# A change to a kernel

A Trainium2 kernel in Tile. Each change is traced through the code before it is run; then its result is given, and at the end why.

## The inputs

From the reference program:

~~~python
kernel_name = 'mk_conv_seq_d2_conv_nchw64_00641c'
def setup_inputs(seed: int = 0):
    np.random.seed(seed)
    _w = jnp.asarray
    def _rec_inputs():
        import jax
        import jax.numpy as jnp
        _gk = jax.random.key(seed)
        x = -0.0005207 + 1.001 * jax.random.normal(jax.random.fold_in(_gk, 1), (8, 64, 64, 64), jnp.float32)
        return x
    x = _rec_inputs()
    def _L0_conv_setup():
        import jax, jax.numpy as jnp
        import numpy as np
        B, C, H, W = (8, 64, 64, 64)
        C8 = C // 8
        key = jax.random.key(seed)
        ks = jax.random.split(key, 4)
        x = jax.random.normal(ks[0], (B, C, H, W), dtype=jnp.float32)
        Wf = jax.random.normal(ks[1], (C8, C), dtype=jnp.float32) * (1.0 / np.sqrt(C))
        Wg = jax.random.normal(ks[2], (C8, C), dtype=jnp.float32) * (1.0 / np.sqrt(C))
        Wh = jax.random.normal(ks[3], (C, C), dtype=jnp.float32) * (1.0 / np.sqrt(C))
        bf = jnp.zeros((C8,), dtype=jnp.float32)
        bg = jnp.zeros((C8,), dtype=jnp.float32)
        bh = jnp.zeros((C,), dtype=jnp.float32)
        return {'x': x, 'Wf': Wf, 'bf': bf, 'Wg': Wg, 'bg': bg, 'Wh': Wh, 'bh': bh}
    _L0_conv_all = _L0_conv_setup()
    _L0_conv_in = {k: v for k, v in _L0_conv_all.items() if k in ('Wf', 'bf', 'Wg', 'bg', 'Wh', 'bh', )}
    del _L0_conv_all
    def _L1_conv_setup():
        import jax, jax.numpy as jnp
        import numpy as np
        GROUPS = 8
        EPS = 1e-05
        def group_norm(x, gamma, beta):
            b, c, h, w = x.shape
            xg = x.reshape(b, GROUPS, c // GROUPS, h, w)
            mu = jnp.mean(xg, axis=(2, 3, 4), keepdims=True)
            var = jnp.mean((xg - mu) ** 2, axis=(2, 3, 4), keepdims=True)
            xn = ((xg - mu) * jax.lax.rsqrt(var + EPS)).reshape(b, c, h, w)
            return xn * gamma[None, :, None, None] + beta[None, :, None, None]
        key = jax.random.key(seed)
        ks = jax.random.split(key, 4)
        b, c, h, w = (4, 64, 64, 64)
        x = jax.random.normal(ks[0], (b, c, h, w), dtype=jnp.float32)
        gamma = jnp.ones((c,), dtype=jnp.float32)
        beta = jnp.zeros((c,), dtype=jnp.float32)
        w_qkv = jax.random.normal(ks[1], (3 * c, c), dtype=jnp.float32) * (1.0 / np.sqrt(c))
        b_qkv = jnp.zeros((3 * c,), dtype=jnp.float32)
        w_proj = jax.random.normal(ks[2], (c, c), dtype=jnp.float32) * (1.0 / np.sqrt(c))
        b_proj = jnp.zeros((c,), dtype=jnp.float32)
        return {'x': x, 'gamma': gamma, 'beta': beta, 'w_qkv': w_qkv, 'b_qkv': b_qkv, 'w_proj': w_proj, 'b_proj': b_proj}
    _L1_conv_all = _L1_conv_setup()
    _L1_conv_in = {k: v for k, v in _L1_conv_all.items() if k in ('gamma', 'beta', 'w_qkv', 'b_qkv', 'w_proj', 'b_proj', )}
    del _L1_conv_all
    return {
        "x": x,
        "L0_conv_Wf": _L0_conv_in["Wf"],
        "L0_conv_bf": _L0_conv_in["bf"],
        "L0_conv_Wg": _L0_conv_in["Wg"],
        "L0_conv_bg": _L0_conv_in["bg"],
        "L0_conv_Wh": _L0_conv_in["Wh"],
        "L0_conv_bh": _L0_conv_in["bh"],
        "L1_conv_gamma": _L1_conv_in["gamma"],
        "L1_conv_beta": _L1_conv_in["beta"],
        "L1_conv_w_qkv": _L1_conv_in["w_qkv"],
        "L1_conv_b_qkv": _L1_conv_in["b_qkv"],
        "L1_conv_w_proj": _L1_conv_in["w_proj"],
        "L1_conv_b_proj": _L1_conv_in["b_proj"],
    }
~~~

## The kernel

This version passes the check below.

~~~python
from contextlib import ExitStack
import concourse.bass as bass
import concourse.tile as tile
from concourse import mybir
from concourse.bass import ds, ts
from concourse.masks import make_identity
from concourse._compat import with_exitstack
F32 = mybir.dt.float32
I32 = mybir.dt.int32
AF = mybir.ActivationFunctionType
ALU = mybir.AluOpType
AX = mybir.AxisListType
PSUM = bass.MemoryType.PSUM
GROUPS = 8
EPS = 1e-5
CW = 512
P = 128
SUM_MIN = 1e-10
SUM_MAX = 1e18
def column(src):
    return src.rearrange("(c o) -> c o", o=1)
@with_exitstack
def kernel_body(
    ctx: ExitStack,
    tc: tile.TileContext,
    x: bass.AP,
    WfT: bass.AP,
    bf: bass.AP,
    WgT: bass.AP,
    bg: bass.AP,
    WhT: bass.AP,
    bh: bass.AP,
    gamma: bass.AP,
    beta: bass.AP,
    WqkvT: bass.AP,
    bqkv: bass.AP,
    WpT: bass.AP,
    bp: bass.AP,
    out: bass.AP,
):
    nc = tc.nc
    args = (x, WfT, bf, WgT, bg, WhT, bh, gamma, beta, WqkvT, bqkv, WpT, bp, out)
    flag = ctx.enter_context(tc.tile_pool(name="flag", bufs=1))
    n_bad = flag.tile([1, 1], I32, name="n_bad")
    fast_path(tc, n_bad, *args)
    reg = nc.values_load(n_bad[0:1, 0:1], min_val=0, max_val=P)
    with tc.If(reg > 0):
        general_path(tc, *args)
@with_exitstack
def fast_path(
    ctx, tc, n_bad, x, WfT, bf, WgT, bg, WhT, bh, gamma, beta, WqkvT, bqkv, WpT, bp, out
):
    nc = tc.nc
    B, C, N = x.shape
    C8 = WfT.shape[1]
    NH = N // 2
    NC = NH // CW
    NT = NH // P
    TPC = CW // P
    GS = C // GROUPS
    const = ctx.enter_context(tc.tile_pool(name="const", bufs=1))
    xpool = ctx.enter_context(tc.tile_pool(name="xpool", bufs=4))
    proj = ctx.enter_context(tc.tile_pool(name="proj", bufs=2))
    ppool = ctx.enter_context(tc.tile_pool(name="ppool", bufs=8))
    work = ctx.enter_context(tc.tile_pool(name="work", bufs=2))
    small = ctx.enter_context(tc.tile_pool(name="small", bufs=2))
    ps_s = ctx.enter_context(tc.tile_pool(name="ps_s", bufs=3, space=PSUM))
    ps_a = ctx.enter_context(tc.tile_pool(name="ps_a", bufs=2, space=PSUM))
    x_tiles = {}
    def load_x(b):
        t = xpool.tile([P, NH], F32, tag="x", name=f"x_{b}")
        for k in range(2):
            for h in range(2):
                nc.sync.dma_start(
                    t[ts(h, C), ts(k, NH // 2)], x[b, :, ds(h * NH + k * (NH // 2), NH // 2)]
                )
        x_tiles[b] = t
    def both(name, src):
        t = const.tile([P, 1], F32, name=name)
        for h in range(2):
            nc.gpsimd.dma_start(t[ts(h, C), :], column(src))
        return t
    def zeros(name):
        t = const.tile([P, P], F32, name=name)
        nc.vector.memset(t, 0.0)
        return t
    def diagonal(name, src):
        t = zeros(name)
        for h in range(2):
            nc.gpsimd.dma_start(t[ts(h, C), ts(h, C)], src)
        return t
    load_x(0)
    wf, wg = zeros("wf"), zeros("wg")
    fb = const.tile([P, 1], F32, name="fb")
    gb = const.tile([P, 1], F32, name="gb")
    nc.vector.memset(fb, 0.0)
    nc.vector.memset(gb, 0.0)
    for h in range(2):
        for p in range(2):
            r = 2 * h + p
            nc.sync.dma_start(wf[ts(h, C), ds(32 * r, C8)], WfT)
            nc.sync.dma_start(wg[ts(p, C), ds(32 * r, C8)], WgT)
            nc.scalar.dma_start(fb[ds(32 * r, C8), :], column(bf))
            nc.scalar.dma_start(gb[ds(32 * r, C8), :], column(bg))
    wh = diagonal("wh", WhT)
    hb = both("hb", bh)
    load_x(1)
    ident = const.tile([P, P], F32, name="ident")
    make_identity(nc, ident)
    ones = const.tile([P, C], F32, name="ones")
    nc.vector.memset(ones, 1.0)
    gavg = const.tile([P, 2, GROUPS, GS], F32, name="gavg")
    nc.gpsimd.memset(gavg, 0.5 / GS)
    for h in range(2):
        for half in range(2):
            rows = gavg[ts(half, C), h, :, :]
            nc.gpsimd.affine_select(
                out=rows, in_=rows, compare_op=ALU.is_ge, fill=0.0,
                base=0, pattern=[[-GS, GROUPS], [0, GS]], channel_multiplier=1,
            )
            nc.gpsimd.affine_select(
                out=rows, in_=rows, compare_op=ALU.is_ge, fill=0.0,
                base=GS - 1, pattern=[[GS, GROUPS], [0, GS]], channel_multiplier=-1,
            )
    gavg = gavg.rearrange("p h g s -> p (h g s)")
    stash = const.tile([P, CW], F32, name="stash")
    def layer1_constants():
        wq = diagonal("wq", WqkvT[:, 0:C])
        wk = const.tile([P, 2, C], F32, name="wk")
        for p in range(2):
            for h in range(2):
                nc.gpsimd.dma_start(wk[ts(p, C), h, :], WqkvT[:, C : 2 * C])
        wp = diagonal("wp", WpT)
        wv = const.tile([C, C], F32, name="wv")
        nc.gpsimd.dma_start(wv, WqkvT[:, 2 * C : 3 * C])
        qb = both("qb", bqkv[0:C])
        kb = both("kb", bqkv[C : 2 * C])
        vb = both("vb", bqkv[2 * C : 3 * C])
        pb = both("pb", bp)
        gam = both("gam", gamma)
        bet = both("bet", beta)
        t0 = ps_s.tile([P, 2, CW], F32, tag="s", name="c_ps0")
        nc.tensor.transpose(t0[:C, 0, 0:C], wv, ident[0:C, 0:C])
        wvt = const.tile([C, 2, C], F32, name="wvt")
        for h in range(2):
            nc.vector.tensor_copy(wvt[:, h, :], t0[:C, 0, 0:C])
        t1 = ps_s.tile([P, 2, CW], F32, tag="s", name="c_ps1")
        nc.tensor.matmul(
            t1[:, 0, 0:C], wvt.rearrange("m h c -> m (h c)"), wp[0:C, 0:C], start=True, stop=True
        )
        wvp = zeros("wvp")
        for h in range(2):
            nc.vector.tensor_copy(wvp[ts(h, C), ts(h, C)], t1[ts(h, C), 0, 0:C])
        t2 = ps_s.tile([P, 2, CW], F32, tag="s", name="c_ps2")
        nc.tensor.matmul(t2[:, 0, 0:1], wvp, bet, start=True, stop=False)
        nc.tensor.matmul(t2[:, 0, 0:1], wp, vb, start=False, stop=True)
        nc.tensor.matmul(t2[:, 1, 0:1], wq, bet, start=True, stop=True)
        pbe = const.tile([P, 1], F32, name="pbe")
        nc.vector.tensor_add(pbe, t2[:, 0, 0:1], pb)
        qbe = const.tile([P, 1], F32, name="qbe")
        nc.vector.tensor_add(qbe, t2[:, 1, 0:1], qb)
        t3 = ps_s.tile([P, 2, CW], F32, tag="s", name="c_ps3")
        nc.tensor.matmul(
            t3[:, 0, 0:1], wk[0:C, :, :].rearrange("m h c -> m (h c)"), bet[0:C, :],
            start=True, stop=True,
        )
        kbe = const.tile([P, 1], F32, name="kbe")
        nc.vector.tensor_add(kbe, t3[:, 0, 0:1], kb)
        return wq, wk, gam, wvp, pbe, qbe, kbe
    def values(vt, src, w, c, name):
        ps = ps_s.tile([P, 2, CW], F32, tag="s", name=name)
        for t in range(TPC):
            nc.tensor.matmul(ps[:, 0, ts(t, P)], src[:, ts(t, P)], w, start=True, stop=True)
        nc.vector.tensor_copy(
            vt[:, :, ts(c, TPC), :],
            ps[:, 0, :].rearrange("k (t p c) -> k p t c", p=2, c=C),
        )
    class Attention:
        def __init__(self, index, b):
            self.index, self.b, self.name = index, b, f"l{self.kind}_{b}"
        def softmax_sums(self, esum, c):
            n = f"{self.name}_{c}"
            z = ps_s.tile([P, 2, CW], F32, tag="s", name=f"z_{n}")
            for h in range(2):
                nc.tensor.matmul(z[ts(h, C), 0, :], ones, esum[:, h, :], start=True, stop=True)
            zs = work.tile([P, CW], F32, tag="zs", name=f"zs_{n}")
            nc.scalar.copy(zs, z[:, 0, :])
            r = work.tile([P, CW], F32, tag="r", name=f"r_{n}")
            nc.vector.reciprocal(r, zs)
            for h in range(2):
                row = (self.index * NC + c) * 2 + h
                nc.sync.dma_start(stash[row : row + 1, :], r[h * C : h * C + 1, :])
            return r
        def finish(self, acc, esum, c):
            n = f"{self.name}_{c}"
            r = self.softmax_sums(esum, c)
            o = work.tile([P, CW], F32, tag="o", name=f"o_{n}")
            nc.vector.tensor_mul(o, acc, r)
            self.residual(o, c)
    class Layer0(Attention):
        kind = 0
        scale = 1.0
        def before(self):
            self.f = proj.tile([P, NH], F32, tag="f", name=f"f_{self.name}")
            self.g = proj.tile([P, NH], F32, tag="g", name=f"g_{self.name}")
            self.vt = proj.tile([P, 2, NT, C], F32, tag="vt", name=f"vt_{self.name}")
            yield from (lambda c=c: self.project(c) for c in range(NC))
        def project(self, c):
            xc = x_tiles[self.b][:, ts(c, CW)]
            ps = ps_s.tile([P, 2, CW], F32, tag="s", name=f"fg_{self.name}_{c}")
            nc.tensor.matmul(ps[:, 0, :], wf, xc, start=True, stop=True)
            nc.tensor.matmul(ps[:, 1, :], wg, xc, start=True, stop=True)
            nc.scalar.activation(self.f[:, ts(c, CW)], ps[:, 0, :], AF.Identity, bias=fb)
            nc.scalar.activation(self.g[:, ts(c, CW)], ps[:, 1, :], AF.Identity, bias=gb)
            values(self.vt, xc, wh, c, f"h_{self.name}_{c}")
        def scores(self, ps_ap, t, p, h, c):
            rows = ds(32 * (2 * h + p), C8)
            nc.tensor.matmul(
                ps_ap, self.g[rows, ts(t, P)], self.f[rows, ts(c, CW)], start=True, stop=True
            )
        def residual(self, o, c):
            xc = x_tiles[self.b][:, ts(c, CW)]
            nc.vector.scalar_tensor_tensor(xc, o, hb, xc, op0=ALU.add, op1=ALU.add)
    class Layer1(Attention):
        kind = 1
        scale = C**-0.5
        def before(self):
            self.q = proj.tile([P, NH], F32, tag="q", name=f"q_{self.name}")
            self.k = proj.tile([P, 2, NH], F32, tag="k", name=f"k_{self.name}")
            self.vt = proj.tile([P, 2, NT, C], F32, tag="vt", name=f"vt_{self.name}")
            yield self.statistics
            yield from (lambda c=c: self.project(c) for c in range(NC))
        def statistics(self):
            n = self.name
            xt = x_tiles[self.b]
            st = small.tile([P, NC, nc.vector.BN_STATS_DIM], F32, tag="st", name=f"st_{n}")
            for c in range(NC):
                nc.vector.bn_stats(st[:, c, :], xt[:, ts(c, CW)])
            mv = small.tile([P, nc.vector.BN_AGGR_DIM], F32, tag="mv", name=f"mv_{n}")
            nc.vector.bn_aggr(mv, st)
            ps = ps_s.tile([P, 2, CW], F32, tag="s", name=f"gn_{n}")
            nc.tensor.matmul(ps[:, 0, 0:1], gavg, mv[:, 0:1], start=True, stop=True)
            self.mu = small.tile([P, 1], F32, tag="mu", name=f"mu_{n}")
            nc.vector.tensor_copy(self.mu, ps[:, 0, 0:1])
            d = small.tile([P, 1], F32, tag="d", name=f"d_{n}")
            nc.vector.tensor_sub(d, mv[:, 0:1], self.mu)
            v = small.tile([P, 1], F32, tag="v", name=f"v_{n}")
            nc.vector.scalar_tensor_tensor(v, d, d, mv[:, 1:2], op0=ALU.mult, op1=ALU.add)
            nc.tensor.matmul(ps[:, 1, 0:1], gavg, v, start=True, stop=True)
            sd = small.tile([P, 1], F32, tag="sd", name=f"sd_{n}")
            nc.vector.tensor_scalar_add(sd, ps[:, 1, 0:1], EPS)
            nc.scalar.activation(sd, sd, AF.Sqrt)
            rs = small.tile([P, 1], F32, tag="rs", name=f"rs_{n}")
            nc.vector.reciprocal(rs, sd)
            self.a = small.tile([P, 1], F32, tag="a", name=f"a_{n}")
            nc.vector.tensor_mul(self.a, rs, gam)
        def project(self, c):
            n = f"{self.name}_{c}"
            xn = work.tile([P, CW], F32, tag="xn", name=f"xn_{n}")
            nc.vector.tensor_scalar(
                xn, x_tiles[self.b][:, ts(c, CW)], self.mu, self.a,
                op0=ALU.subtract, op1=ALU.mult,
            )
            ps = ps_s.tile([P, 2, CW], F32, tag="s", name=f"k_{n}")
            for p in range(2):
                nc.tensor.matmul(
                    ps[:, p, :], wk[ts(p, C), :, :].rearrange("m h c -> m (h c)"),
                    xn[ts(p, C), :], start=True, stop=True,
                )
            nc.scalar.activation(self.k[:, :, ts(c, CW)], ps, AF.Identity, bias=kbe)
            ps = ps_s.tile([P, 2, CW], F32, tag="s", name=f"q_{n}")
            nc.tensor.matmul(ps[:, 0, :], wq, xn, start=True, stop=True)
            nc.scalar.activation(self.q[:, ts(c, CW)], ps[:, 0, :], AF.Identity, bias=qbe)
            values(self.vt, xn, wvp, c, f"v_{n}")
        def scores(self, ps_ap, t, p, h, c):
            nc.tensor.matmul(
                ps_ap, self.k[ts(h, C), p, ts(t, P)], self.q[ts(h, C), ts(c, CW)],
                start=True, stop=True,
            )
        def residual(self, o, c):
            y = work.tile([P, CW], F32, tag="y", name=f"y_{self.name}_{c}")
            nc.vector.scalar_tensor_tensor(
                y, o, pbe, x_tiles[self.b][:, ts(c, CW)], op0=ALU.add, op1=ALU.add
            )
            for h in range(2):
                nc.sync.dma_start(out[self.b, :, ds(h * NH + c * CW, CW)], y[ts(h, C), :])
    def attend(at, units):
        nsteps = NC * NT
        spread = nsteps - NT // 2
        done = 0
        late = None
        ready = None
        acc = esum = None
        def weigh(c, t, es):
            nonlocal acc, esum, late
            if t == 0:
                acc = ps_a.tile([P, CW], F32, tag="a", name=f"acc_{at.name}_{c}")
                esum = work.tile([P, 2, CW], F32, tag="esum", name=f"esum_{at.name}_{c}")
            for p in range(2):
                for h in range(2):
                    nc.tensor.matmul(
                        acc[ts(h, C), :], at.vt[:, p, t, :], es[p][:, h, :],
                        start=(t == 0 and p == 0), stop=(t == NT - 1 and p == 1),
                    )
            if t == 0:
                nc.vector.tensor_add(esum, es[0], es[1])
            else:
                for p in range(2):
                    nc.vector.tensor_add(esum, esum, es[p])
            if t == NT - 1:
                late = lambda a=acc, e=esum: at.finish(a, e, c)
        for s in range(nsteps):
            c, t = divmod(s, NT)
            pss = []
            for p in range(2):
                ps = ps_s.tile([P, 2, CW], F32, tag="s", name=f"s_{at.name}_{s}_{p}")
                for h in range(2):
                    at.scores(ps[:, h, :], t, p, h, c)
                pss.append(ps)
            es = []
            for p in range(2):
                e = ppool.tile([P, 2, CW], F32, tag="e", name=f"e_{at.name}_{s}_{p}")
                nc.scalar.activation(e, pss[p], AF.Exp, scale=at.scale)
                es.append(e)
            if ready is not None:
                weigh(*ready)
            ready = (c, t, es)
            while done < len(units) and done * spread < len(units) * (s + 1):
                units[done]()
                done += 1
            if late is not None and t == 2:
                late()
                late = None
        weigh(*ready)
        late()
        for u in units[done:]:
            u()
    order = [(0, 0)]
    for b in range(1, B):
        order += [(0, b), (1, b - 1)]
    order.append((1, B - 1))
    seq = [(Layer0 if l == 0 else Layer1)(i, b) for i, (l, b) in enumerate(order)]
    for u in seq[0].before():
        u()
    wq, wk, gam, wvp, pbe, qbe, kbe = layer1_constants()
    for i, at in enumerate(seq):
        if i + 2 < len(seq) and seq[i + 2].kind == 0 and seq[i + 2].b not in x_tiles:
            load_x(seq[i + 2].b)
        nxt = list(seq[i + 1].before()) if i + 1 < len(seq) else []
        attend(at, nxt)
    ok = work.tile([P, CW], F32, tag="ok", name="ok")
    nc.vector.tensor_scalar(ok, stash, 1.0 / SUM_MAX, None, op0=ALU.is_ge)
    nc.vector.scalar_tensor_tensor(ok, stash, 1.0 / SUM_MIN, ok, op0=ALU.is_le, op1=ALU.mult)
    least = small.tile([P, 1], F32, tag="least", name="least")
    nc.vector.tensor_reduce(least, ok, axis=AX.X, op=ALU.min)
    bad = small.tile([P, 1], F32, tag="bad", name="bad")
    nc.vector.tensor_scalar(bad, least, -1.0, 1.0, op0=ALU.mult, op1=ALU.add)
    ps = ps_s.tile([P, 2, CW], F32, tag="s", name="bad_ps")
    nc.tensor.matmul(ps[0:1, 0, 0:1], bad, ones[:, 0:1], start=True, stop=True)
    nc.vector.tensor_copy(n_bad, ps[0:1, 0, 0:1])
@with_exitstack
def general_path(
    ctx, tc, x, WfT, bf, WgT, bg, WhT, bh, gamma, beta, WqkvT, bqkv, WpT, bp, out
):
    nc = tc.nc
    B, C, N = x.shape
    C8 = WfT.shape[1]
    NT = N // P
    NC = N // CW
    GS = C // GROUPS
    NR = 4
    NH = N // 2
    const = ctx.enter_context(tc.tile_pool(name="g_const", bufs=1))
    xpool = ctx.enter_context(tc.tile_pool(name="g_xpool", bufs=1))
    ppool = ctx.enter_context(tc.tile_pool(name="g_ppool", bufs=3))
    work = ctx.enter_context(tc.tile_pool(name="g_work", bufs=2))
    small = ctx.enter_context(tc.tile_pool(name="g_small", bufs=2))
    ps_s = ctx.enter_context(tc.tile_pool(name="g_ps_s", bufs=3, space=PSUM))
    ps_a = ctx.enter_context(tc.tile_pool(name="g_ps_a", bufs=2, space=PSUM))
    wf = const.tile([C, P], F32, name="wf")
    wg = const.tile([C, P], F32, name="wg")
    fb = const.tile([P, 1], F32, name="fb")
    gb = const.tile([P, 1], F32, name="gb")
    for t in (wf, wg, fb, gb):
        nc.vector.memset(t, 0.0)
    for r in range(NR):
        nc.gpsimd.affine_select(
            out=gb, in_=gb, compare_op=ALU.not_equal, fill=1.0,
            base=-(32 * r + C8), pattern=[[0, 1]], channel_multiplier=1,
        )
    for r in range(NR):
        nc.sync.dma_start(wf[:, ds(32 * r, C8)], WfT)
        nc.sync.dma_start(wg[:, ds(32 * r, C8)], WgT)
        nc.sync.dma_start(fb[ds(32 * r, C8), :], column(bf))
        nc.sync.dma_start(gb[ds(32 * r, C8), :], column(bg))
    wh = const.tile([C, C], F32, name="wh")
    nc.sync.dma_start(wh, WhT)
    wq = const.tile([C, P], F32, name="wq")
    wk = const.tile([C, P], F32, name="wk")
    wv = const.tile([C, C], F32, name="wv")
    wp = const.tile([C, C], F32, name="wp")
    qb = const.tile([P, 1], F32, name="qb")
    kb = const.tile([P, 1], F32, name="kb")
    vb = const.tile([C, 1], F32, name="vb")
    pb = const.tile([C, 1], F32, name="pb")
    hb = const.tile([C, 1], F32, name="hb")
    gam = const.tile([C, 1], F32, name="gam")
    bet = const.tile([C, 1], F32, name="bet")
    for r in range(2):
        nc.sync.dma_start(wq[:, ts(r, C)], WqkvT[:, 0:C])
        nc.sync.dma_start(wk[:, ts(r, C)], WqkvT[:, C : 2 * C])
        nc.sync.dma_start(qb[ts(r, C), :], column(bqkv[0:C]))
        nc.sync.dma_start(kb[ts(r, C), :], column(bqkv[C : 2 * C]))
    nc.sync.dma_start(wv, WqkvT[:, 2 * C : 3 * C])
    nc.sync.dma_start(wp, WpT)
    nc.sync.dma_start(vb, column(bqkv[2 * C : 3 * C]))
    nc.sync.dma_start(pb, column(bp))
    nc.sync.dma_start(hb, column(bh))
    nc.sync.dma_start(gam, column(gamma))
    nc.sync.dma_start(bet, column(beta))
    ident = const.tile([P, P], F32, name="ident")
    make_identity(nc, ident)
    gavg = const.tile([C, GROUPS, GS], F32, name="gavg")
    nc.gpsimd.memset(gavg, 1.0 / GS)
    nc.gpsimd.affine_select(
        out=gavg, in_=gavg, compare_op=ALU.is_ge, fill=0.0,
        base=0, pattern=[[-GS, GROUPS], [0, GS]], channel_multiplier=1,
    )
    nc.gpsimd.affine_select(
        out=gavg, in_=gavg, compare_op=ALU.is_ge, fill=0.0,
        base=GS - 1, pattern=[[GS, GROUPS], [0, GS]], channel_multiplier=-1,
    )
    gavg = gavg.rearrange("p g s -> p (g s)")
    pbe = const.tile([C, 1], F32, name="pbe")
    t0 = ps_s.tile([P, 2, CW], F32, tag="s", name="pbe_ps")
    nc.tensor.matmul(t0[:C, 0, 0:1], wp, vb, start=True, stop=True)
    nc.vector.tensor_add(pbe, t0[:C, 0, 0:1], pb)
    f_sb = const.tile([P, N], F32, name="f_sb")
    g_sb = const.tile([P, N // NR], F32, name="g_sb")
    q_sb = const.tile([C + 1, N], F32, name="q_sb")
    k_sb = const.tile([C + 1, N], F32, name="k_sb")
    q_hi = const.tile([P, N], F32, name="q_hi")
    k_hi = const.tile([P, NH], F32, name="k_hi")
    nc.gpsimd.memset(k_sb[C : C + 1, :], 1.0)
    vts = []
    for i in range(2):
        t = const.tile([P, NT, P], F32, name=f"vt_{i}")
        nc.gpsimd.memset(t[:, :, C:P], 1.0)
        vts.append(t)
    def values_t(vt, src, w, c, name):
        ps = ps_s.tile([P, 2, CW], F32, tag="s", name=name)
        for t in range(CW // P):
            nc.tensor.matmul(ps[:, 0, ts(t, C)], src[:, ts(t, P)], w, start=True, stop=True)
        nc.vector.tensor_copy(
            vt[:, ds(c * (CW // P), CW // P), 0:C],
            ps[:, 0, 0 : (CW // P) * C].rearrange("p (t c) -> p t c", c=C),
        )
    def shift_rows(mx, rows, name):
        negm = small.tile([P, NT], F32, tag="negm", name=f"negm_{name}")
        nc.vector.tensor_reduce(negm, mx, axis=AX.X, op=ALU.max, negate=True)
        ps = ps_s.tile([P, 2, CW], F32, tag="s", name=f"negm_ps_{name}")
        nc.tensor.transpose(ps[:NT, 0, 0:P], negm, ident)
        row = small.tile([NT, P], F32, tag="negr", name=f"negr_{name}")
        nc.vector.tensor_copy(row, ps[:NT, 0, 0:P])
        for r in rows:
            nc.sync.dma_start(r.rearrange("o (t p) -> o t p", p=P), row)
    def normalised(acc, name):
        rden = work.tile([C, CW], F32, tag="rden", name=f"rden_{name}")
        nc.vector.reciprocal(rden, acc[C:P, :])
        o = work.tile([C, CW], F32, tag="o", name=f"o_{name}")
        nc.vector.tensor_mul(o, acc[0:C, :], rden)
        return o
    class Layer0:
        kind = 0
        scale = 1.0
        def __init__(self, xt, vt):
            self.x, self.vt, self.name = xt, vt, "g0"
            self.chunks = [0, 2, 4, 6, 1, 3, 5, 7]
            self.keys = [
                ((2 * h) * (NT // NR) + t, (2 * h + 1) * (NT // NR) + t)
                for t in range(NT // NR)
                for h in range(NR // 2)
            ]
        def before(self):
            self.mx = small.tile([P, NT, NC // 2], F32, tag="mx", name=f"mx_{self.name}")
            yield from (lambda c=c: self.project(c) for c in range(NC))
            yield from (
                lambda i=i, k=k: self.piece(i, k) for i in range(NT) for k in range(NC // 2)
            )
            rows = [f_sb[ds(32 * r + C8, 1), :] for r in range(NR)]
            yield lambda: shift_rows(self.mx, rows, self.name)
        def project(self, c):
            xc = self.x[:, ts(c, CW)]
            ps = ps_s.tile([P, 2, CW], F32, tag="s", name=f"fg_{self.name}_{c}")
            nc.tensor.matmul(ps[:, 0, :], wf, xc, start=True, stop=True)
            nc.tensor.matmul(ps[:, 1, :], wg, xc, start=True, stop=True)
            nc.scalar.activation(f_sb[:, ts(c, CW)], ps[:, 0, :], AF.Identity, bias=fb)
            r = c // 2
            nc.vector.tensor_scalar_add(
                g_sb[ts(r, 32), ts(c % 2, CW)], ps[ts(r, 32), 1, :], gb[ts(r, 32), :]
            )
            values_t(self.vt, xc, wh, c, f"h_{self.name}_{c}")
        def piece(self, i, k):
            ps = ps_s.tile([P, 2, CW], F32, tag="s", name=f"p1_{self.name}_{i}_{k}")
            for h in range(2):
                c = self.chunks[2 * k + h]
                rows = ds(32 * (c // 2), C8)
                nc.tensor.matmul(
                    ps[:, h, :], f_sb[rows, ts(i, P)], g_sb[rows, ts(c % 2, CW)],
                    start=True, stop=True,
                )
            nc.vector.tensor_reduce(self.mx[:, i, k : k + 1], ps, axis=AX.XY, op=ALU.max)
        def scores(self, ps_ap, j, ib):
            r, t = divmod(j, NT // NR)
            rows = ds(32 * r, C8 + 1)
            nc.tensor.matmul(
                ps_ap, g_sb[rows, ts(t, P)], f_sb[rows, ts(ib, CW)], start=True, stop=True
            )
        def finish(self, acc, ib):
            o = normalised(acc, f"{self.name}_{ib}")
            xc = self.x[:, ts(ib, CW)]
            nc.vector.scalar_tensor_tensor(xc, o, hb, xc, op0=ALU.add, op1=ALU.add)
            return None
    class Layer1:
        kind = 1
        scale = C**-0.5
        keys = [(2 * p, 2 * p + 1) for p in range(NT // 2)]
        def __init__(self, xt, vt, out):
            self.x, self.vt, self.out, self.name = xt, vt, out, "g1"
        def before(self):
            self.mx = small.tile([P, NT, NC // 2], F32, tag="mx", name=f"mx_{self.name}")
            yield self.statistics
            yield from (lambda c=c: self.project(c) for c in range(NC))
            yield from (
                lambda i=i, k=k: self.piece(i, k) for i in range(NT) for k in range(NC // 2)
            )
            yield lambda: shift_rows(self.mx, [q_sb[C : C + 1, :]], self.name)
        def statistics(self):
            n = self.name
            xt = self.x
            st = small.tile([C, NC, nc.vector.BN_STATS_DIM], F32, tag="st", name=f"st_{n}")
            for c in range(NC):
                nc.vector.bn_stats(st[:, c, :], xt[:, ts(c, CW)])
            mv = small.tile([C, nc.vector.BN_AGGR_DIM], F32, tag="mv", name=f"mv_{n}")
            nc.vector.bn_aggr(mv, st)
            ps = ps_s.tile([P, 2, CW], F32, tag="s", name=f"gn_{n}")
            nc.tensor.matmul(ps[:C, 0, 0:1], gavg, mv[:, 0:1], start=True, stop=True)
            self.mu = small.tile([C, 1], F32, tag="mu", name=f"mu_{n}")
            nc.vector.tensor_copy(self.mu, ps[:C, 0, 0:1])
            d = small.tile([C, 1], F32, tag="d", name=f"d_{n}")
            nc.vector.tensor_sub(d, mv[:, 0:1], self.mu)
            v = small.tile([C, 1], F32, tag="v", name=f"v_{n}")
            nc.vector.scalar_tensor_tensor(v, d, d, mv[:, 1:2], op0=ALU.mult, op1=ALU.add)
            nc.tensor.matmul(ps[:C, 1, 0:1], gavg, v, start=True, stop=True)
            sd = small.tile([C, 1], F32, tag="sd", name=f"sd_{n}")
            nc.vector.tensor_scalar_add(sd, ps[:C, 1, 0:1], EPS)
            nc.scalar.activation(sd, sd, AF.Sqrt)
            rs = small.tile([C, 1], F32, tag="rs", name=f"rs_{n}")
            nc.vector.reciprocal(rs, sd)
            self.a = small.tile([C, 1], F32, tag="a", name=f"a_{n}")
            nc.vector.tensor_mul(self.a, rs, gam)
        def project(self, c):
            n = f"{self.name}_{c}"
            xn = work.tile([C, CW], F32, tag="xn", name=f"xn_{n}")
            nc.vector.tensor_scalar(
                xn, self.x[:, ts(c, CW)], self.mu, self.a,
                op0=ALU.subtract, op1=ALU.mult,
            )
            nc.vector.tensor_scalar_add(xn, xn, bet)
            ps = ps_s.tile([P, 2, CW], F32, tag="s", name=f"qk_{n}")
            nc.tensor.matmul(ps[:, 0, :], wq, xn, start=True, stop=True)
            nc.tensor.matmul(ps[:, 1, :], wk, xn, start=True, stop=True)
            nc.scalar.activation(
                q_sb[0:C, ts(c, CW)], ps[0:C, 0, :], AF.Identity, bias=qb[0:C, :]
            )
            nc.vector.tensor_scalar_add(q_hi[C:P, ts(c, CW)], ps[C:P, 0, :], qb[C:P, :])
            nc.scalar.activation(
                k_sb[0:C, ts(c, CW)], ps[0:C, 1, :], AF.Identity, bias=kb[0:C, :]
            )
            if c >= NC // 2:
                nc.vector.tensor_scalar_add(
                    k_hi[C:P, ts(c - NC // 2, CW)], ps[C:P, 1, :], kb[C:P, :]
                )
            values_t(self.vt, xn, wv, c, f"v_{n}")
        def piece(self, i, k):
            ps = ps_s.tile([P, 2, CW], F32, tag="s", name=f"p1_{self.name}_{i}_{k}")
            nc.tensor.matmul(
                ps[:, 0, :], q_sb[0:C, ts(i, P)], k_sb[0:C, ts(k, CW)], start=True, stop=True
            )
            nc.tensor.matmul(
                ps[:, 1, :], q_hi[C:P, ts(i, P)], k_hi[C:P, ts(k, CW)], start=True, stop=True
            )
            nc.vector.tensor_reduce(self.mx[:, i, k : k + 1], ps, axis=AX.XY, op=ALU.max)
        def scores(self, ps_ap, j, ib):
            nc.tensor.matmul(
                ps_ap, k_sb[:, ts(j, P)], q_sb[:, ts(ib, CW)], start=True, stop=True
            )
        def finish(self, acc, ib):
            o = normalised(acc, f"{self.name}_{ib}")
            def projection():
                n = f"{self.name}_{ib}"
                ps = ps_s.tile([P, 2, CW], F32, tag="s", name=f"pr_{n}")
                nc.tensor.matmul(ps[:C, 0, :], wp, o, start=True, stop=True)
                y = work.tile([C, CW], F32, tag="y", name=f"y_{n}")
                nc.vector.scalar_tensor_tensor(
                    y, ps[:C, 0, :], pbe, self.x[:, ts(ib, CW)],
                    op0=ALU.add, op1=ALU.add,
                )
                nc.sync.dma_start(self.out[:, ts(ib, CW)], y)
            return projection
    def pass_two(at):
        late = None
        ready = None
        acc = None
        def weigh(ib, p, e):
            nonlocal acc, late
            if p == 0:
                acc = ps_a.tile([P, CW], F32, tag="a", name=f"acc_{at.name}_{ib}")
            last = len(at.keys) - 1
            for h in range(2):
                nc.tensor.matmul(
                    acc, at.vt[:, at.keys[p][h], :], e[:, h, :],
                    start=(p == 0 and h == 0), stop=(p == last and h == 1),
                )
            if p == last:
                late = at.finish(acc, ib)
        for s in range(NC * len(at.keys)):
            ib, p = divmod(s, len(at.keys))
            ps = ps_s.tile([P, 2, CW], F32, tag="s", name=f"p2_{at.name}_{s}")
            for h in range(2):
                at.scores(ps[:, h, :], at.keys[p][h], ib)
            e = ppool.tile([P, 2, CW], F32, tag="e", name=f"e_{at.name}_{s}")
            nc.scalar.activation(e, ps, AF.Exp, scale=at.scale)
            if ready is not None:
                weigh(*ready)
            ready = (ib, p, e)
            if late is not None and p == 5:
                late()
                late = None
        weigh(*ready)
        if late is not None:
            late()
    with tc.For_i(0, B) as b:
        xt = xpool.tile([C, N], F32, tag="x", name="g_x")
        nc.sync.dma_start(xt, x[ds(b, 1), :, :].rearrange("o c n -> (o c) n"))
        for at in (
            Layer0(xt, vts[0]),
            Layer1(xt, vts[1], out[ds(b, 1), :, :].rearrange("o c n -> (o c) n")),
        ):
            for u in at.before():
                u()
            pass_two(at)
def kernel(**inputs):
    import numpy as _np
    import concourse.bacc as _bacc
    import concourse.tile as _tile
    from concourse import mybir as _mybir
    from concourse.bass_utils import run_bass_kernel_spmd as _run
    a = {n: _np.asarray(v) for n, v in inputs.items()}
    b, c, h, w = a["x"].shape
    laid = [
        ("x", a["x"].reshape(b, c, h * w)),
        ("WfT", a["L0_conv_Wf"].T),
        ("bf", a["L0_conv_bf"]),
        ("WgT", a["L0_conv_Wg"].T),
        ("bg", a["L0_conv_bg"]),
        ("WhT", a["L0_conv_Wh"].T),
        ("bh", a["L0_conv_bh"]),
        ("gamma", a["L1_conv_gamma"]),
        ("beta", a["L1_conv_beta"]),
        ("WqkvT", a["L1_conv_w_qkv"].T),
        ("bqkv", a["L1_conv_b_qkv"]),
        ("WpT", a["L1_conv_w_proj"].T),
        ("bp", a["L1_conv_b_proj"]),
    ]
    nc = _bacc.Bacc("TRN2", target_bir_lowering=False, num_devices=1)
    arrays, args = {}, []
    for name, v in laid:
        v = _np.ascontiguousarray(v)
        arrays[f"in_{name}_dram"] = v
        args.append(
            nc.dram_tensor(
                f"in_{name}_dram", v.shape, _mybir.dt.from_np(v.dtype), kind="ExternalInput"
            ).ap()
        )
    args.append(
        nc.dram_tensor("out_0_dram", (b, c, h * w), F32, kind="ExternalOutput").ap()
    )
    with _tile.TileContext(nc) as tc:
        kernel_body(tc, *args)
    r = _run(nc, [arrays], core_ids=[0])
    return r.results[0]["out_0_dram"].reshape(b, c, h, w)
~~~

## The check

Each version is built for the chip and then run in the instruction-level simulator with its race detector on. The run must end, and the outputs must be finite and agree with the reference within bounds. A version can fail by a data race, a semaphore race, a deadlock, NaN or inf, wrong values, a read of memory that it has not written, or a refusal by the build. The simulator fills memory that was never written with NaN and refuses most reads of bytes that still belong to an earlier tile. Tile gives a tile its slot at its first write; tiles of one tag take their slots in the order in which the code first writes them, while other ready work may be reordered; a deadlock over slots is found when the kernel is built. The race detector takes semaphore waits and drains, with what follows from them, as order. Queue order serves between TensorE's matmuls and transposes, except in the row-tile case below; on another engine it does not order a compute instruction's write after an earlier compute instruction's read, whatever the distance. It also counts as data races, when nothing orders them, two engines on one PSUM bank and 32-partition quadrant, reads included; two matmuls from different row tiles of one tiling mode into one bank and quadrant; and two Pool instructions in which different Q7 cores both read or both write the same 16 partitions, the cores being counted from each operand's start partition. A wait on an engine's compute instruction covers its earlier compute instructions. Most reads of SBUF or PSUM bytes last written under another tensor's name are refused, padding included.

## Change 1, to the kernel above

~~~diff
--- before.py
+++ after.py
@@ -6,6 +6,7 @@
 from concourse.masks import make_identity
 from concourse._compat import with_exitstack
 F32 = mybir.dt.float32
+F32R = mybir.dt.float32r
 I32 = mybir.dt.int32
 AF = mybir.ActivationFunctionType
 ALU = mybir.AluOpType
@@ -61,9 +62,10 @@
     const = ctx.enter_context(tc.tile_pool(name="const", bufs=1))
     xpool = ctx.enter_context(tc.tile_pool(name="xpool", bufs=4))
     proj = ctx.enter_context(tc.tile_pool(name="proj", bufs=2))
-    ppool = ctx.enter_context(tc.tile_pool(name="ppool", bufs=8))
+    ppool = ctx.enter_context(tc.tile_pool(name="ppool", bufs=5))
     work = ctx.enter_context(tc.tile_pool(name="work", bufs=2))
     small = ctx.enter_context(tc.tile_pool(name="small", bufs=2))
+    dram = ctx.enter_context(tc.tile_pool(name="dram", bufs=1, space=bass.MemoryType.DRAM))
     ps_s = ctx.enter_context(tc.tile_pool(name="ps_s", bufs=3, space=PSUM))
     ps_a = ctx.enter_context(tc.tile_pool(name="ps_a", bufs=2, space=PSUM))
     x_tiles = {}
@@ -93,15 +95,24 @@
     wf, wg = zeros("wf"), zeros("wg")
     fb = const.tile([P, 1], F32, name="fb")
     gb = const.tile([P, 1], F32, name="gb")
-    nc.vector.memset(fb, 0.0)
-    nc.vector.memset(gb, 0.0)
+    lane = const.tile([P, 1], I32, name="lane")
+    nc.gpsimd.iota(lane, pattern=[[0, 1]], base=0, channel_multiplier=1)
+    def low_rows(name, bit):
+        hit = const.tile([P, 1], I32, name=f"{name}_bit")
+        nc.vector.tensor_single_scalar(hit, lane, bit, op=ALU.bitwise_and)
+        t = const.tile([P, 1], F32, name=name)
+        nc.vector.tensor_scalar(t, hit, -1.0 / bit, None, op0=ALU.mult)
+        return t
+    fmask, gmask = low_rows("fmask", 2 * C8), low_rows("gmask", C8)
     for h in range(2):
         for p in range(2):
             r = 2 * h + p
-            nc.sync.dma_start(wf[ts(h, C), ds(32 * r, C8)], WfT)
-            nc.sync.dma_start(wg[ts(p, C), ds(32 * r, C8)], WgT)
-            nc.scalar.dma_start(fb[ds(32 * r, C8), :], column(bf))
-            nc.scalar.dma_start(gb[ds(32 * r, C8), :], column(bg))
+            for j in range(4):
+                rows = ds(32 * r + C8 * j, C8)
+                nc.sync.dma_start(wf[ts(h, C), rows], WfT)
+                nc.scalar.dma_start(wg[ts(p, C), rows], WgT)
+                nc.gpsimd.dma_start(fb[rows, :], column(bf))
+                nc.gpsimd.dma_start(gb[rows, :], column(bg))
     wh = diagonal("wh", WhT)
     hb = both("hb", bh)
     load_x(1)
@@ -123,7 +134,10 @@
                 base=GS - 1, pattern=[[GS, GROUPS], [0, GS]], channel_multiplier=-1,
             )
     gavg = gavg.rearrange("p h g s -> p (h g s)")
-    stash = const.tile([P, CW], F32, name="stash")
+    stash = const.tile([P, 2 * B * NC * 2 * CW // P], F32, name="stash")
+    recips = [
+        dram.tile([P, 2 * CW // P], F32, name=f"recips_{i}") for i in range(2 * B * NC)
+    ]
     def layer1_constants():
         wq = diagonal("wq", WqkvT[:, 0:C])
         wk = const.tile([P, 2, C], F32, name="wk")
@@ -178,31 +192,41 @@
     class Attention:
         def __init__(self, index, b):
             self.index, self.b, self.name = index, b, f"l{self.kind}_{b}"
-        def softmax_sums(self, esum, c):
-            n = f"{self.name}_{c}"
-            z = ps_s.tile([P, 2, CW], F32, tag="s", name=f"z_{n}")
-            for h in range(2):
-                nc.tensor.matmul(z[ts(h, C), 0, :], ones, esum[:, h, :], start=True, stop=True)
-            zs = work.tile([P, CW], F32, tag="zs", name=f"zs_{n}")
-            nc.scalar.copy(zs, z[:, 0, :])
-            r = work.tile([P, CW], F32, tag="r", name=f"r_{n}")
-            nc.vector.reciprocal(r, zs)
-            for h in range(2):
-                row = (self.index * NC + c) * 2 + h
-                nc.sync.dma_start(stash[row : row + 1, :], r[h * C : h * C + 1, :])
-            return r
         def finish(self, acc, esum, c):
             n = f"{self.name}_{c}"
-            r = self.softmax_sums(esum, c)
-            o = work.tile([P, CW], F32, tag="o", name=f"o_{n}")
-            nc.vector.tensor_mul(o, acc, r)
-            self.residual(o, c)
+            raw = self.total(acc, n)
+            zt = small.tile([P, 2 * CW // P], F32, tag="zt", name=f"zt_{n}")
+            r = work.tile([P, CW], F32, tag="r", name=f"r_{n}")
+            def sums():
+                z = ps_s.tile([P, 2, CW], F32, tag="s", name=f"z_{n}")
+                for h in range(2):
+                    nc.tensor.matmul(
+                        z[ts(h, C), 0, :], ones, esum[:, h, :], start=True, stop=True
+                    )
+                zs = work.tile([P, CW], F32, tag="zs", name=f"zs_{n}")
+                nc.scalar.copy(zs, z[:, 0, :])
+                for h in range(2):
+                    nc.sync.dma_start(zt[ts(h, C), :], zs[h * C : h * C + 1, :])
+            def reciprocals():
+                dealt = recips[self.index * NC + c]
+                rt = stash[:, ts(self.index * NC + c, 2 * CW // P)]
+                nc.vector.reciprocal(rt, zt)
+                nc.sync.dma_start(dealt, rt)
+                for h in range(2):
+                    row = dealt[ts(h, C), :].rearrange("p e -> (p e)")
+                    nc.sync.dma_start(r[ts(h, C), :], row.partition_broadcast(C))
+            def result():
+                o = work.tile([P, CW], F32, tag="o", name=f"o_{n}")
+                nc.vector.tensor_mul(o, raw, r)
+                self.residual(o, c)
+            return [(2, sums), (4, reciprocals), (8, result)]
     class Layer0(Attention):
         kind = 0
+        banks = 1
         scale = 1.0
         def before(self):
-            self.f = proj.tile([P, NH], F32, tag="f", name=f"f_{self.name}")
-            self.g = proj.tile([P, NH], F32, tag="g", name=f"g_{self.name}")
+            self.f = proj.tile([P, NH], F32R, tag="f", name=f"f_{self.name}")
+            self.g = proj.tile([P, NH], F32R, tag="g", name=f"g_{self.name}")
             self.vt = proj.tile([P, 2, NT, C], F32, tag="vt", name=f"vt_{self.name}")
             yield from (lambda c=c: self.project(c) for c in range(NC))
         def project(self, c):
@@ -210,19 +234,37 @@
             ps = ps_s.tile([P, 2, CW], F32, tag="s", name=f"fg_{self.name}_{c}")
             nc.tensor.matmul(ps[:, 0, :], wf, xc, start=True, stop=True)
             nc.tensor.matmul(ps[:, 1, :], wg, xc, start=True, stop=True)
-            nc.scalar.activation(self.f[:, ts(c, CW)], ps[:, 0, :], AF.Identity, bias=fb)
-            nc.scalar.activation(self.g[:, ts(c, CW)], ps[:, 1, :], AF.Identity, bias=gb)
+            for i, (dst, bias, mask) in enumerate(((self.f, fb, fmask), (self.g, gb, gmask))):
+                n = f"{i}_{self.name}_{c}"
+                full = work.tile([P, CW], F32, tag="full", name=f"full{n}")
+                nc.scalar.activation(full, ps[:, i, :], AF.Identity, bias=bias)
+                high = work.tile([P, CW], F32R, tag="high", name=f"high{n}")
+                nc.vector.tensor_copy(high, full)
+                nc.vector.scalar_tensor_tensor(
+                    dst[:, ts(c, CW)], high.bitcast(F32), mask, full,
+                    op0=ALU.mult, op1=ALU.add,
+                )
             values(self.vt, xc, wh, c, f"h_{self.name}_{c}")
         def scores(self, ps_ap, t, p, h, c):
-            rows = ds(32 * (2 * h + p), C8)
+            rows = ts(2 * h + p, 32)
             nc.tensor.matmul(
                 ps_ap, self.g[rows, ts(t, P)], self.f[rows, ts(c, CW)], start=True, stop=True
             )
+        def weigh(self, acc, e, t, p, start, stop):
+            for h in range(2):
+                nc.tensor.matmul(
+                    acc[0][ts(h, C), :], self.vt[:, p, t, :], e[:, h, :], start=start, stop=stop
+                )
+        def total(self, acc, n):
+            raw = work.tile([P, CW], F32, tag="raw", name=f"raw_{n}")
+            nc.scalar.copy(raw, acc[0])
+            return raw
         def residual(self, o, c):
             xc = x_tiles[self.b][:, ts(c, CW)]
             nc.vector.scalar_tensor_tensor(xc, o, hb, xc, op0=ALU.add, op1=ALU.add)
     class Layer1(Attention):
         kind = 1
+        banks = 2
         scale = C**-0.5
         def before(self):
             self.q = proj.tile([P, NH], F32, tag="q", name=f"q_{self.name}")
@@ -273,10 +315,24 @@
             nc.scalar.activation(self.q[:, ts(c, CW)], ps[:, 0, :], AF.Identity, bias=qbe)
             values(self.vt, xn, wvp, c, f"v_{n}")
         def scores(self, ps_ap, t, p, h, c):
-            nc.tensor.matmul(
-                ps_ap, self.k[ts(h, C), p, ts(t, P)], self.q[ts(h, C), ts(c, CW)],
-                start=True, stop=True,
-            )
+            for m in range(2):
+                nc.tensor.matmul(
+                    ps_ap[ts(m, C), :], self.k[ts(h, C), p, ds(t * P + m * C, C)],
+                    self.q[ts(h, C), ts(c, CW)], start=True, stop=True,
+                )
+        def weigh(self, acc, e, t, p, start, stop):
+            for m in range(2):
+                for h in range(2):
+                    nc.tensor.matmul(
+                        acc[m][ts(h, C), :], self.vt[ts(m, C), p, t, :], e[ts(m, C), h, :],
+                        start=start, stop=stop,
+                    )
+        def total(self, acc, n):
+            part = work.tile([P, CW], F32, tag="part", name=f"part_{n}")
+            nc.scalar.copy(part, acc[0])
+            raw = work.tile([P, CW], F32, tag="raw", name=f"raw_{n}")
+            nc.vector.tensor_add(raw, acc[1], part)
+            return raw
         def residual(self, o, c):
             y = work.tile([P, CW], F32, tag="y", name=f"y_{self.name}_{c}")
             nc.vector.scalar_tensor_tensor(
@@ -284,31 +340,35 @@
             )
             for h in range(2):
                 nc.sync.dma_start(out[self.b, :, ds(h * NH + c * CW, CW)], y[ts(h, C), :])
+    step = 0
+    pending = []
+    def run_due(now):
+        while pending and pending[0][0] <= now:
+            pending.pop(0)[1]()
     def attend(at, units):
+        nonlocal step
         nsteps = NC * NT
         spread = nsteps - NT // 2
         done = 0
-        late = None
         ready = None
         acc = esum = None
-        def weigh(c, t, es):
-            nonlocal acc, esum, late
+        def weigh(c, t, e):
+            nonlocal acc, esum
             if t == 0:
-                acc = ps_a.tile([P, CW], F32, tag="a", name=f"acc_{at.name}_{c}")
-                esum = work.tile([P, 2, CW], F32, tag="esum", name=f"esum_{at.name}_{c}")
+                acc = [
+                    ps_a.tile([P, CW], F32, tag="a", name=f"acc_{at.name}_{c}_{m}")
+                    for m in range(at.banks)
+                ]
+                esum = work.tile([P, 2, 2, CW], F32, tag="esum", name=f"esum_{at.name}_{c}")
             for p in range(2):
-                for h in range(2):
-                    nc.tensor.matmul(
-                        acc[ts(h, C), :], at.vt[:, p, t, :], es[p][:, h, :],
-                        start=(t == 0 and p == 0), stop=(t == NT - 1 and p == 1),
-                    )
+                at.weigh(acc, e[:, p], t, p, t == 0 and p == 0, t == NT - 1 and p == 1)
             if t == 0:
-                nc.vector.tensor_add(esum, es[0], es[1])
+                nc.vector.tensor_copy(esum, e)
             else:
-                for p in range(2):
-                    nc.vector.tensor_add(esum, esum, es[p])
+                nc.vector.tensor_add(esum, esum, e)
             if t == NT - 1:
-                late = lambda a=acc, e=esum: at.finish(a, e, c)
+                nc.vector.tensor_add(esum[:, 0], esum[:, 0], esum[:, 1])
+                pending.extend((step + n, w) for n, w in at.finish(acc, esum[:, 0], c))
         for s in range(nsteps):
             c, t = divmod(s, NT)
             pss = []
@@ -317,22 +377,18 @@
                 for h in range(2):
                     at.scores(ps[:, h, :], t, p, h, c)
                 pss.append(ps)
-            es = []
+            e = ppool.tile([P, 2, 2, CW], F32, tag="e", name=f"e_{at.name}_{s}")
             for p in range(2):
-                e = ppool.tile([P, 2, CW], F32, tag="e", name=f"e_{at.name}_{s}_{p}")
-                nc.scalar.activation(e, pss[p], AF.Exp, scale=at.scale)
-                es.append(e)
+                nc.scalar.activation(e[:, p], pss[p], AF.Exp, scale=at.scale)
             if ready is not None:
                 weigh(*ready)
-            ready = (c, t, es)
+            ready = (c, t, e)
             while done < len(units) and done * spread < len(units) * (s + 1):
                 units[done]()
                 done += 1
-            if late is not None and t == 2:
-                late()
-                late = None
+            step += 1
+            run_due(step)
         weigh(*ready)
-        late()
         for u in units[done:]:
             u()
     order = [(0, 0)]
@@ -348,7 +404,8 @@
             load_x(seq[i + 2].b)
         nxt = list(seq[i + 1].before()) if i + 1 < len(seq) else []
         attend(at, nxt)
-    ok = work.tile([P, CW], F32, tag="ok", name="ok")
+    run_due(step + NT)
+    ok = work.tile(list(stash.shape), F32, tag="ok", name="ok")
     nc.vector.tensor_scalar(ok, stash, 1.0 / SUM_MAX, None, op0=ALU.is_ge)
     nc.vector.scalar_tensor_tensor(ok, stash, 1.0 / SUM_MIN, ok, op0=ALU.is_le, op1=ALU.mult)
     least = small.tile([P, 1], F32, tag="least", name="least")
~~~

### Trace

1. The diff in order.
 - F32R is added.
 - ppool goes from 8 to 5 bufs, and a DRAM pool is added.
 - The fb/gb memsets are replaced by `lane`, `fmask` and `gmask`. Weights and biases are replicated four times per 32 rows.
 - stash is reshaped and `recips` is added in DRAM.
 - `finish` splits into three delayed pieces, with new tags zt and raw.
 - Layer0 f/g become F32R through new tags full and high, and its scores contract 32 rows.
 - Layer1 scores and weigh use 64x64 tiles with two acc banks and tag part.
 - `attend` uses one e tile [P,2,2,CW], esum [P,2,2,CW], and a global `step`/`pending`.
 - `run_due(step + NT)` comes at the end, and ok takes stash's shape.

2. Sizes: N=4096, NH=2048, CW=512, NC=4, NT=16, C=64, C8=8, B=8. stash width is 2·8·4·2·512/128 = 512 columns, 2048 B, the same as before. ts(i, 8) for i up to 63 ends at 512, so it is filled exactly.

3. Are fb and gb fully written without a memset? rows = 32r+8j with r and j each 0..3 covers 0..127. wf and wg keep `zeros`, and the DMAs fill the needed 32 columns of each block. Every byte has a writer.

4. Is the split arithmetic right? fmask is -(lane&16)/16 and gmask is -(lane&8)/8. Groups j=0,1 of f hold high and j=2,3 hold full-high. g alternates on j. The 32-row product gives hh+hl+lh+ll, which is the full product. The scalar_tensor_tensor and the copy into `high` both write F32R, and `high.bitcast(F32)` reads the same tile.

5. PSUM banks: ps_s is 3·2=6 and ps_a is 2, so 8. Do different row tiles share a bank?
 - Layer0 scores: row tile 2h+p goes to bank h of ps p, one row tile per bank.
 - Layer1 scores: row tile h goes to bank h, with column tile m. One row tile again.
 - Layer1 weigh: `acc[m]` takes only row tile m. Its start clears the two quadrants of h, and each column half has its own start. Clean.
 - Layer1 takes both ps_a slots. `total` is issued inside `finish`, before the next chunk's first write, so the slots can free.

6. SBUF total, in bytes per partition, since e and esum doubled and four work tags appeared.
 - xpool: 4 · 8192 = 32768.
 - proj, 2 bufs: f 8192, g 8192, q 8192, k 16384, vt 2·16·64·4=8192. Sum 49152, doubled 98304.
 - ppool: e is 2·2·512·4 = 8192, times 5 = 40960.
 - work, 2 bufs: full, high, raw, part, zs, r, o, xn, y, ok are ten tags of 2048, so 40960. esum 8192·2 = 16384. Sum 57344.
 - These four pools: 32768+98304+40960+57344 = 229376.
 - const: ten 512 B tiles (wf, wg, wh, ident, gavg, wq, wk, wp, wvt, wvp) = 5120; ones and wv 512; stash 2048; seventeen [P,1] tiles at 32 B = 544. Sum 8224.
 - small adds several hundred more, and flag adds 32.
 The total exceeds 237600 B.

7. What is the limit? The Trainium skill's SBUF page gives 224 KiB active per partition (229376 B) and about 208 KiB (212992 B) usable after the descriptor scratch. The four large pools alone equal the whole active size, so the total is over by about 24 KiB against the usable size.

8. Cross-check of this count against the passing code. xpool 32768, proj 98304, ppool 8·4096=32768. work: zs, r, o, xn, y, ok = 24576 plus esum 8192 = 32768. Sum 196608; const about 8.1 KB brings it to about 205000, under 212992. The method agrees with a passing version. Could the tags overlap in lifetime so space is shared? Each tag of an open pool owns its bufs slots, and all these pools are open through ctx until fast_path returns. Counting ok once instead of twice saves only 2048. Nothing closes the excess.

9. Remaining place: delayed pieces. The last chunk of attend 0 is finished after the loop with step=64, so its pieces are due at 66, 68 and 72. Is anything reading x_0 earlier? Attend 1's units are those of seq[2] = (1,0). At s=0, `0 < len(units)` holds, so `statistics` is issued before step becomes 65. It reads all four chunks of x_0, while `residual(o, 3)` is issued at step 72. The removed `late()` after the loop used to place that residual first. Layer 1's statistics for image 0 would therefore use an un-updated quarter of x_0. For b≥1 a full attend lies between, so only b=0 is affected. This is a second fault of wrong values, of unknown size against the bound.

10. Order of pending: +2, +4, +8 with 16 steps between chunks keeps the list sorted. zt is written in `sums`, read in `reciprocals`; r is written at +4, read at +8. The DRAM write to `dealt` and its reads go through a tracked tile. esum has two slots, and the use at +2 precedes the slot's reuse by the chunk after next. Nothing fails here. At the end, `run_due(step + NT)` clears the last three before stash is read.

11. Weighing: the SBUF excess is certain on every schedule and is met at build. The early statistics of image 0 would only show if the kernel could be built. The forecast is a refusal for lack of space in SBUF.

Verdict before the run: the build refuses it (chance of passing: 3 in 100).

### Result

The version was refused by the build.

~~~text
ValueError: Not enough space for pool "work" with 56 kb per partition, max_allocated=0 in MemoryType.SB. There was 31.78125 kb per partition left
  Pool allocated at kernel.py:66
  line 747, in kernel: kernel_body(tc, *args)
~~~

## Trying a fix

Step 6 found it: pool "work" asks its 57344 B, the message's 56 kb, with 31.78125 kb left. Layers 0 and 1 can share `proj` slots, f with q and g with k, as they share vt. Step 9's early statistics strike images 0 and 7; units must wait for `result`.

~~~diff
--- before.py
+++ after.py
@@ -226,6 +226,6 @@
         scale = 1.0
         def before(self):
-            self.f = proj.tile([P, NH], F32R, tag="f", name=f"f_{self.name}")
-            self.g = proj.tile([P, NH], F32R, tag="g", name=f"g_{self.name}")
+            self.f = proj.tile([P, NH], F32R, tag="q", name=f"f_{self.name}")
+            self.g = proj.tile([P, NH], F32R, tag="k", name=f"g_{self.name}")
             self.vt = proj.tile([P, 2, NT, C], F32, tag="vt", name=f"vt_{self.name}")
             yield from (lambda c=c: self.project(c) for c in range(NC))
@@ -384,5 +384,5 @@
                 weigh(*ready)
             ready = (c, t, e)
-            while done < len(units) and done * spread < len(units) * (s + 1):
+            while s >= 8 and done < len(units) and done * spread < len(units) * (s + 1):
                 units[done]()
                 done += 1
~~~

Sharing two tags takes 32 kb from `proj`, so 63.78 kb remain for the 56 kb of `work` and under 1 kb of `small`. Two slots per tag serve the current and the next attention, as for vt. The previous residual is issued at s = 7, units start at s = 8, so both early statistics are cured. What remains is risk in F32R and F32 tiles sharing slots, and in parts of the change that were never built. Chance of passing: 77 in 100.

The patched version passed the check.

The pass confirms that the pools now fit, with F32R and F32 tiles in shared slots, and that the outputs are within bounds; the patched version was not run on a chip. The patch cures both faults. No run here tested the shared tags without the guard `s >= 8`, so the size of step 9's error stays unknown. The guard moves the first unit of each attend that has units from s=0 to s=8, also where no unit reads a pending `residual`; the later units were due after s=8 already. Its 8 must follow `(8, result)`.

## Why change 1 failed

The rule is the build's: every open SBUF pool reserves, for each tag, `bufs` slots of its largest tile, and a pool must fit in what the earlier ones leave. The Trainium skill's SBUF page puts the usable size at about 208 KiB per partition. Before the change `e` and `esum` were half as large and `work` had four tags fewer, so the same `proj` still fitted.

On a chip. The build refuses this version, so no program exists and nothing reaches a chip.

The trace in hindsight. The forecast was right, by the right cause. Steps 6 and 7 decided it, and step 8's check on the passing kernel (196608 B plus const) recounts correctly.

Step 9 is partly false: "only b=0 is affected". `order` ends (0,7), (1,6), (1,7), so the statistics of image 7 are issued at s=0 of attend 14, right after attend 13, while chunk 3's `residual` falls due eight steps in. Images 0 and 7 are both affected. No run showed this second fault by itself.

To carry over. When a change doubles a tile or adds tags while other pools stay open, add up tags × bufs × bytes for every open SBUF pool against about 208 KiB per partition. When work is deferred across stages, check every adjacent pair of attends, with the units that the second one issues for the entry after it in the order list, including the irregular last entries.
